# A change to a kernel

A Trainium2 kernel in Tile for eight cores. Each change is traced through the code before it is run; then its result is given, and at the end why.

## The inputs

From the reference program:

~~~python
kernel_name = 'mk_flamingo_gated_d1_seqx_r4_5069a5'
~~~

The reference program's inputs, by name, type and shape, before any split over the cores:

~~~text
x: bfloat16 [8, 512, 256]
ctx_1024: bfloat16 [8, 512, 256]
g_xattn: bfloat16 [1]
g_ffn: bfloat16 [1]
L0_xattn_Wq: bfloat16 [256, 256]
L0_xattn_Wkv: bfloat16 [32, 256]
L0_xattn_Wc: bfloat16 [256, 256]
L0_ffn_gate_w: bfloat16 [256, 8]
L0_ffn_w1: bfloat16 [8, 256, 1024]
L0_ffn_b1: bfloat16 [8, 1024]
L0_ffn_w2: bfloat16 [8, 1024, 256]
L0_ffn_b2: bfloat16 [8, 256]
~~~

## The kernel

This version passes the check below. Parts that the changes do not touch are left out, as marked.

~~~python
import contextlib
import concourse.bass as bass
import concourse.tile as tile
from concourse import mybir
from concourse.libnrt import PhysicalAddress
from concourse.replica_groups import get_dma_mask_from_physical, logical_to_physical_core_id
F32 = mybir.dt.float32
BF = mybir.dt.bfloat16
U32 = mybir.dt.uint32
AF = mybir.ActivationFunctionType
OP = mybir.AluOpType
AX = mybir.AxisListType
CAP = 96
GATHERED = (8, 4)
EPS = 1e-5
BANKS = {"L": 3, "S": 2, "O": 2, "V": 1, "E": 2}
def input_shard_spec():
    b = ("core_a", "core_b", "hbm")
    return {"x": (b, None, None), "ctx_1024": (b, None, None)}
def kernel(tc, ins, outs):
    nc = tc.nc
    out = outs[0]
    V, A, G, T, S = nc.vector, nc.scalar, nc.gpsimd, nc.tensor, nc.sync
    with (
        tc.sbuf_pool(name="cst", bufs=1) as cst,
        tc.sbuf_pool(name="wts", bufs=1) as wts,
        tc.sbuf_pool(name="act", bufs=1) as act,
        tc.sbuf_pool(name="wrk", bufs=4) as wrk,
        tc.sbuf_pool(name="exp", bufs=4) as exp,
        tc.sbuf_pool(name="lng", bufs=2) as lng,
        tc.sbuf_pool(name="min4", bufs=4) as min4,
        tc.psum_pool(name="ps", bufs=1) as ps,
        tc.tile_pool(name="dram", bufs=1, space=bass.MemoryType.DRAM) as dram,
        tc.manual_schedule(),
    ):
        def sb(shape, dt, name, pool=act, **k):
            return pool.tile(shape, dt, name=name, **k)
        phase = []
        def new_phase(name):
            if phase:
                phase.pop().close()
            st = contextlib.ExitStack()
            st.pool = st.enter_context(tc.psum_pool(name=name, bufs=1))
            phase.append(st)
        def pt(tag, shape, dt=F32, name=None):
            attention = tag == "S" and phase[0].pool.name == "psa"
            return (ps if tag in "OV" else phase[0].pool).tile(shape, dt, name=name or ("p" + tag), tag=tag,
                                                              bufs=1 if attention else BANKS[tag])
        new_phase("psp")
        x_sb = sb([128, 4, 256], BF, "x_sb")
        c_sb = sb([128, 4, 256], BF, "c_sb")
        wq = sb([128, 2, 256], BF, "wq")
        wkv = sb([32, 256], BF, "wkv")
        wc = sb([128, 2, 256], BF, "wc")
        gw = sb([128, 2, 8], BF, "gw")
        b1r = sb([64, 128], BF, "b1r")
        b2 = sb([8, 256], BF, "b2")
        gg = sb([128, 2], BF, "gg")
        tg = sb([128, 2], F32, "tg")
        tmp1 = sb([128, 1], F32, "tmp1")
        V.memset(tmp1[:], 0.0)
        cin = ins["ctx_1024"][0].rearrange("(p t) d -> p t d", t=4)
        S.dma_start(out=wq[:], in_=ins["L0_xattn_Wq"].rearrange("(k p) d -> p k d", p=128))
        A.dma_start(out=c_sb[:, 0:2, :], in_=cin[:, 0:2, :])
        S.dma_start(out=c_sb[:, 2:4, :], in_=cin[:, 2:4, :])
        A.dma_start(out=x_sb[:], in_=ins["x"][0].rearrange("(p t) d -> p t d", t=4))
        A.activation(tmp1[:], tmp1[:], AF.Exp)
        S.dma_start(out=wkv[:], in_=ins["L0_xattn_Wkv"][:, :])
        S.dma_start(out=wc[:], in_=ins["L0_xattn_Wc"].rearrange("(k p) d -> p k d", p=128))
        S.dma_start(out=gg[:, 0:1], in_=ins["g_xattn"][None, :].to_broadcast([128, 1]))
        S.dma_start(out=gg[:, 1:2], in_=ins["g_ffn"][None, :].to_broadcast([128, 1]))
        S.dma_start(out=gw[:], in_=ins["L0_ffn_gate_w"].rearrange("(k p) e -> p k e", p=128))
        S.dma_start(out=b1r[:], in_=ins["L0_ffn_b1"].rearrange("e (f p) -> (e f) p", p=128))
        S.dma_start(out=b2[:], in_=ins["L0_ffn_b2"][:, :])
        b2s = sb([CAP, 8, 256], BF, "b2s")
        S.dma_start(out=b2s[:], in_=ins["L0_ffn_b2"][None, :, :].to_broadcast([CAP, 8, 256]))
        w1s, w2s = [], []
        for e in range(8):
# ... lines 79 to 92 left out
        V.memset(mean[:], 1.0 / 256)
        G.affine_select(out=ident[:], in_=onesb[:], compare_op=OP.is_equal, fill=0.0, base=0,
                        pattern=[[-1, 128]], channel_multiplier=1)
        G.affine_select(out=tri0[:], in_=onesb[:], compare_op=OP.is_gt, fill=0.0, base=0,
                        pattern=[[1, 128]], channel_multiplier=-1)
        G.affine_select(out=tri[:], in_=tri0[:], compare_op=OP.not_equal, fill=-256.0, base=0,
                        pattern=[[-1, 128]], channel_multiplier=1)
        iota = sb([128, 256], BF, "iota", cst)
        G.iota(iota[:, 0:192], pattern=[[1, 192]], base=-256, channel_multiplier=0,
               allow_small_or_imprecise_dtypes=True)
        G.iota(iota[:, 192:256], pattern=[[1, 64]], base=-128, channel_multiplier=0,
               allow_small_or_imprecise_dtypes=True)
        iota8 = sb([128, 2, 2, 8], F32, "iota8", cst)
        G.iota(iota8[:], pattern=[[0, 4], [1, 8]], base=0, channel_multiplier=0,
               allow_small_or_imprecise_dtypes=True)
        base8 = sb([128, 2, 8], F32, "base8", cst)
        G.iota(base8[:], pattern=[[0, 2], [CAP, 8]], base=256, channel_multiplier=0,
               allow_small_or_imprecise_dtypes=True)
        hm = sb([128, 8], F32, "hm", cst)
        hmt = sb([128, 8], F32, "hmt", cst)
        G.affine_select(out=hmt[:], in_=onesf[:, 0:8], compare_op=OP.is_ge, fill=0.0, base=0,
                        pattern=[[-16, 8]], channel_multiplier=1)
        G.affine_select(out=hm[:], in_=hmt[:], compare_op=OP.is_ge, fill=0.0, base=15,
                        pattern=[[16, 8]], channel_multiplier=-1)
# ... lines 117 to 121 left out
        for hf in range(2):
# ... lines 123 to 126 left out
        def rstd_of(mv, n, name):
            rs = sb([128, n], F32, name + "rs")
            ve = sb([128, n], F32, name + "ve")
            G.tensor_scalar(ve[:], mv[:, :, 1], EPS, None, op0=OP.add)
            G.tensor_tensor(rs[:], ve[:], nhalf[:, 0:n], op=OP.pow)
            return rs
        def warm(tag, n):
            fill(pt(tag, [128, 512], name="warm"), n)
        def fill(bank, n):
            for i in range(n):
                T.matmul(bank[:], lhsT=onesb[:], rhs=onesb[:, None, :].to_broadcast([128, 4, 128]), start=True, stop=True)
# ... lines 138 to 144 left out
        for k in range(2):
            V.bn_aggr(mvqs[k][:], sts[k][:])
        for k in range(2):
            V.tensor_scalar(wqcs[k][:], wq[:, k, :], mvqs[k][:, 0:1], None, op0=OP.subtract)
        def transposes(src, tag):
            ps2 = [pt(tag, [128, 512], BF, name="tr") for d in range(2)]
            for d in range(2):
                for t in range(4):
                    T.transpose(ps2[d][:, t * 128:(t + 1) * 128], src[:, t, d * 128:(d + 1) * 128], ident[:])
            return ps2
        cT_ps = transposes(c_sb, "S")
        w_ps = pt("L", [128, 2, 288], BF, name="wkvq")
        for d in range(2):
            T.transpose(w_ps[:, d, 256:288], wkv[:, d * 128:(d + 1) * 128], ident[0:32, 0:32])
        for k in range(2):
            for d in range(2):
                T.transpose(w_ps[:, d, k * 128:(k + 1) * 128], wq[:, k, d * 128:(d + 1) * 128], ident[:])
        xr_ps = transposes(x_sb, "L")
        cTs = [sb([128, 512], BF, f"cT{d}") for d in range(2)]
        wqT = sb([128, 2, 256], BF, "wqT")
        wkvT = sb([128, 2, 144], BF, "wkvT")
        gks = [sb([128, 512], BF, f"gk{m}") for m in range(2)]
        xrs = [sb([128, 512], BF, f"xr{m}") for m in range(2)]
        g_ps = [pt("O", [128, 512]) for m in range(2)]
        mvs = [sb([128, 2, 2], F32, f"mv1_{hf}") for hf in range(2)]
        def stats1(t):
            st = sb([128, 6], F32, "st1", wrk)
            V.bn_stats(st[:], x_sb[:, t, :])
            V.bn_aggr(mvs[t // 2][:, t % 2, :], st[:])
        A.copy(cTs[0][:], cT_ps[0][:])
        V.tensor_copy(cTs[1][:], cT_ps[1][:])
        for m in range(2):
            for k in range(2):
                T.matmul(g_ps[m][:], lhsT=wqcs[k][:, m * 128:(m + 1) * 128], rhs=cTs[k][:], start=(k == 0), stop=(k == 1))
        A.copy(xrs[0][:], xr_ps[0][:])
        stats1(0)
        V.tensor_copy(xrs[1][:], xr_ps[1][:])
        stats1(1)
        A.copy(gks[0][:], g_ps[0][:])
        V.tensor_copy(gks[1][:], g_ps[1][:])
        stats1(2)
        A.copy(wkvT[:, :, 0:128].rearrange("p k (r i) -> p k r i", r=8),
               w_ps[:, :, None, 256:272].to_broadcast([128, 2, 8, 16]))
        A.copy(wkvT[:, :, 128:144], w_ps[:, :, 272:288])
        A.copy(wqT[:], w_ps[:, :, 0:256])
        rss = {}
        def rstd1(hf):
            rss[hf] = rstd_of(mvs[hf], 2, f"a{hf}")
# ... lines 193 to 199 left out
        def score(t, k):
            T.matmul(scs[t][:], lhsT=xrs[k][:, t * 128:(t + 1) * 128], rhs=gks[k][:], start=(k == 0), stop=(k == 1))
        def sign(t):
            V.tensor_reduce(nmxs[t][:], scs[t][:], axis=AX.X, op=OP.max, negate=(t < 3))
            if t == 3:
                V.tensor_scalar(sgns[t][:], scs[t][:], nmxs[t][:], 0.0, op0=OP.is_equal, op1=OP.add, accum_out=ssums[1][:])
                return
            A.activation(sgns[t][:], scs[t][:], AF.Sign, bias=nmxs[t][:], accum_out=ssums[t // 3][:, t % 3:t % 3 + 1])
        def tie(c):
            if c == 0:
                V.tensor_scalar(tiess[c][:], ssums[c][:], 512.0, None, op0=OP.add)
            with nc.allow_low_precision("0/1 row weights"):
                V.reciprocal(rws[c][:], (tiess if c == 0 else ssums)[c][:])
        kp = sb([128, 4, 128], BF, "kp")
        vp = sb([128, 4, 16], F32, "vp")
        kv_pss = []
        def kvproj(jj):
            kv_ps = pt("S", [128, 2, 256])
            for j in range(2):
                jb = jj * 2 + j
                for k in range(2):
                    T.matmul(kv_ps[:, j, 0:144], lhsT=cTs[k][:, jb * 128:(jb + 1) * 128], rhs=wkvT[:, k, :],
                             start=(j == 0 and k == 0), stop=(j == 1 and k == 1), skip_group_check=True)
            kv_pss.append(kv_ps)
        xhs = [sb([128, 2, 256], BF, f"xh{hf}") for hf in range(2)]
        def normx(t):
            hf, c = divmod(t, 2)
            V.tensor_scalar(xhs[hf][:, c, :], x_sb[:, t, :], mvs[hf][:, c, 0:1], rss[hf][:, c:c + 1],
                            op0=OP.subtract, op1=OP.mult)
        xTs = [sb([128, 2, 256], BF, f"xT{hf}") for hf in range(2)]
        qTs = [sb([128, 2, 256], BF, f"qT{hf}") for hf in range(2)]
        xTp = {}
        def xtrans(hf):
            xTp[hf] = pt("S", [128, 2, 2, 128], BF)
            for t in range(2):
                for d in range(2):
                    T.transpose(xTp[hf][:, d, t, :], xhs[hf][:, t, d * 128:(d + 1) * 128], ident[:])
        def qproj(hf):
            q_ps = pt("S", [128, 2, 256])
            for m in range(2):
                for k in range(2):
                    T.matmul(q_ps[:, m, :], lhsT=wqT[:, k, m * 128:(m + 1) * 128], rhs=xTs[hf][:, k, :],
                             start=(m == 0 and k == 0), stop=(m == 1 and k == 1), skip_group_check=True)
            if hf == 0:
                A.copy(qTs[hf][:], q_ps[:])
            else:
                V.tensor_copy(qTs[hf][:], q_ps[:])
        wcT = sb([128, 2, 256], BF, "wcT")
        b1T = sb([128, 64], F32, "b1T")
        gwc = sb([128, 2, 8], BF, "gwc")
        htg = sb([128, 2], F32, "htg")
        for t in range(4):
            for k in range(2):
                score(t, k)
            if t == 1:
                kvproj(0)
                kvproj(1)
        for jj in range(2):
            A.copy(kp[:, jj * 2:jj * 2 + 2, :], kv_pss[jj][:, :, 0:128])
            A.copy(vp[:, jj * 2:jj * 2 + 2, :], kv_pss[jj][:, :, 128:144])
        wcT_ps = pt("O", [128, 2, 256], BF)
        for k in range(2):
            for d in range(2):
                T.transpose(wcT_ps[:, d, k * 128:(k + 1) * 128], wc[:, k, d * 128:(d + 1) * 128], ident[:])
        b1_ps = pt("O", [128, 64], BF)
        T.transpose(b1_ps[:], b1r[:], ident[0:64, 0:64])
        warm("S", 7)
        for t in range(4):
            sign(t)
        A.activation(tg[:], gg[:], AF.Tanh)
        A.activation(wcT[:], wcT_ps[:], AF.Copy, scale=tg[:, 0:1])
        A.copy(b1T[:], b1_ps[:])
        tie(1)
        tie(0)
        normx(0)
        normx(1)
        cn_ps = pt("L", [128, 4])
        def counts(t):
            rw = rws[t // 3][:, t % 3:t % 3 + 1]
            if t < 3:
                T.matmul(cn_ps[:], lhsT=onesb[:], rhs=rw.to_broadcast([128, 4]), start=(t == 0), stop=False,
                         skip_group_check=True)
            for j in range(4):
                T.matmul(cn_ps[:, j:j + 1], lhsT=sgns[t][:, j * 128:(j + 1) * 128], rhs=rw,
                         start=False, stop=(j == 3 and t == 3), skip_group_check=True)
        for t in range(4):
            counts(t)
        xtrans(0)
# ... lines 288 to 304 left out
        for j in range(4):
            V.tensor_scalar(Ps[j][:], iota[:], rk[:, j:j + 1], None, op0=OP.is_equal)
        stats1(3)
        rstd1(1)
# ... lines 309 to 314 left out
        def kmask(r):
            a, b = 2 * r, 2 * r + 1
            V.tensor_scalar(ksts[r][:, 0:192], kTb[:, 0:192], hm[:, a:a + 1], None, op0=OP.mult)
            V.tensor_scalar(ksts[r][:, 192:384], kTb[:, 128:320], hm[:, b:b + 1], None, op0=OP.mult)
        V.tensor_copy(kTb[:, 0:192], kT_ps[:])
        A.activation(ksts[0][:, 192:256], kTb[:, 128:192], AF.Copy, scale=hm[:, 1:2])
        V.tensor_scalar(ksts[0][:, 0:192], kTb[:, 0:192], hm[:, 0:1], None, op0=OP.mult)
        V.tensor_copy(kTb[:, 192:320], kTb[:, 0:128])
        kmask(1)
        V.tensor_scalar(ksts[0][:, 256:384], kTb[:, 0:128], hm[:, 1:2], None, op0=OP.mult)
        kmask(2)
        kmask(3)
        vx = sb([128, 4, 17], BF, "vx")
        V.tensor_tensor(vx[:, :, 0:16], vp[:], cnt[:, :, None].to_broadcast([128, 4, 16]), op=OP.mult)
        V.tensor_copy(vx[:, :, 16], cnt[:])
        v0 = sb([128, 17], BF, "v0")
        def values():
            v_ps = pt("S", [128, 2, 17])
            for s in range(2):
                for j in range(4):
                    T.matmul(v_ps[:, s, :], lhsT=Ps[j][:, s * 128:(s + 1) * 128], rhs=vx[:, j, :],
                             start=(s == 0 and j == 0), stop=(s == 1 and j == 3), skip_group_check=True)
            V.tensor_copy(v0[:], v_ps[:, 0, :])
            V.tensor_copy(v1[0:64, 0:17], v_ps[0:64, 1, :])
            V.tensor_copy(v1[64:128, 17:34], v_ps[64:128, 1, :])
        def gates():
            gm_ps = pt("S", [128, 8])
            for k in range(2):
                T.matmul(gm_ps[:], lhsT=mean[:], rhs=gw[:, k, :], start=(k == 0), stop=(k == 1))
            V.tensor_tensor(gwc[:], gw[:], gm_ps[:, None, :].to_broadcast([128, 2, 8]), op=OP.subtract)
            V.tensor_scalar(htg[:, 0:1], tg[:, 1:2], 0.5, None, op0=OP.mult)
            V.tensor_scalar(htg[:, 1:2], tg[:, 1:2], -0.5, None, op0=OP.mult)
        o_bfs = [sb([128, 2, 2, 128], BF, f"o_bf{hf}") for hf in range(2)]
        oTs = [sb([128, 2, 2, 128], BF, f"oT{hf}") for hf in range(2)]
        opvs = {}
        exs = {}
        def qk(hf, kind, g):
            exs[hf, kind, g] = ex = sb([128, 2, 2, 256], BF, "ex", exp)
            if hf == g == 0 and kind == "A":
                lgs = [pt("OV"[r], [128, 2, 256], name="lg") for r in range(2)]
            else:
                lg = pt("E", [128, 2, 2, 256])
                lgs = [lg[:, r] for r in range(2)]
            for r in range(2):
                for j in range(2):
                    m = j if kind == "C" else "AB".index(kind)
                    keys = slice(256, 384) if kind == "C" else (slice(128, 256), slice(0, 128))[j]
                    T.matmul(lgs[r][:, j, :], lhsT=ksts[2 * g + r][:, keys], rhs=qTs[hf][:, m, :], start=(j == 0),
                             stop=(j == 1), skip_group_check=True)
            if hf == g == 0 and kind == "A":
                for r in range(2):
                    A.activation(ex[:, r], lgs[r][:], AF.Exp, scale=0.25)
            else:
                A.activation(ex[:], lg[:], AF.Exp, scale=0.25)
        def pv(hf, kind, g):
            if kind == "A" and g == 0:
                for m in range(2):
                    opvs[hf, m] = pt("VO"[m], [128, 2, 8, 17], name="opv")
            for r in (2 * g, 2 * g + 1):
                ex = exs[hf, kind, g][:, r - 2 * g]
                for t in range(2):
                    tt = slice(t * 128, (t + 1) * 128)
                    if kind == "C":
                        for m in range(2):
                            T.matmul(opvs[hf, m][:, t, 2 * r + 1, :], lhsT=ex[:, m, tt], rhs=v0[:], start=False,
                                     stop=(r == 3 and t == 1), skip_group_check=True)
                    else:
                        dst = opvs[hf, "AB".index(kind)][:, t, 2 * r:2 * r + 2, :]
                        T.matmul(dst, lhsT=ex[:, 0, tt], rhs=v1[:], start=(r == 0 and t == 0), stop=False,
                                 skip_group_check=True)
                        T.matmul(dst[:, 0, :], lhsT=ex[:, 1, tt], rhs=v0[:], start=False, stop=False,
                                 skip_group_check=True)
        def norm(hf, m):
            opv = opvs[hf, m]
            rec = sb([128, 2, 8], F32, "rec", wrk)
            V.reciprocal(rec[:], opv[:, :, :, 16])
            V.tensor_tensor(o_bfs[hf][:, m].rearrange("p t (h i) -> p t h i", h=8),
                            opv[:, :, :, 0:16], rec[:, :, :, None].to_broadcast([128, 2, 8, 16]), op=OP.mult)
        def otrans(hf):
            oT_ps = pt("S", [128, 2, 2, 128], BF)
            for m in range(2):
                for t in range(2):
                    T.transpose(oT_ps[:, m, t, :], o_bfs[hf][:, m, t, :], ident[:])
            V.tensor_copy(oTs[hf][:], oT_ps[:])
        accs = {}
        R = {}
        def outproj(hf, d):
            if d == 0:
                R[hf] = {"mv": [sb([128, 1, 2], F32, f"mv{hf}{t}") for t in range(2)], "rs": []}
                accs[hf] = pt("O" if hf < 2 else "V", [128, 2, 256], name=f"acc{hf}")
            for t in range(2):
                T.matmul(accs[hf][:, t, :], lhsT=oTs[hf][:, d, t, :], rhs=wcT[:, d, :], start=(d == 0 and t == 0),
                         stop=False, skip_group_check=True)
        def r_copy(hf):
            r = R[hf]
            r["xw"] = xw = sb([128, 2, 256], BF, f"xw{hf}")
            for t in range(2):
                V.tensor_tensor(xw[:, t, :], accs[hf][:, t, :], x_sb[:, hf % 2 * 2 + t, :], op=OP.add)
        def r_stats(hf, t):
            st = sb([128, 6], F32, "st2", wrk)
            V.bn_stats(st[:], R[hf]["xw"][:, t, :])
            V.bn_aggr(R[hf]["mv"][t][:, 0, :], st[:])
        def r_trans(hf):
            r = R[hf]
            r["x2T_ps"] = x2T_ps = pt("S", [128, 2, 2, 128], BF)
            for t in range(2):
                for d in range(2):
                    T.transpose(x2T_ps[:, d, t, :], r["xw"][:, t, d * 128:(d + 1) * 128], ident[:])
        def r_evac(hf):
            r = R[hf]
            r["x2T"] = x2T = sb([128, 2, 2, 128], BF, f"x2T{hf}")
            V.tensor_copy(x2T[:], r["x2T_ps"][:])
        def r_rstd(hf, t):
            R[hf]["rs"].append(rstd_of(R[hf]["mv"][t], 1, f"b{hf}{t}"))
# ... lines 429 to 444 left out
        def r_df(hf):
            r = R[hf]
            mx, eq = r["mx"], r["eq"]
            df0 = sb([128, 2], F32, f"df0{hf}")
            r["df"] = df = sb([128, 2], F32, f"df{hf}")
            G.tensor_tensor(df0[:], mx[:, :, 0], mx[:, :, 1], op=OP.subtract)
            G.tensor_tensor(eq[:, :, 1], r["Mb"][:], eq[:, :, 0], op=OP.subtract)
            for t in range(2):
                G.tensor_tensor(df[:, t:t + 1], df0[:, t:t + 1], r["rs"][t][:], op=OP.mult)
        def r_gate_exact(hf):
            r = R[hf]
# ... lines 456 to 468 left out
            r["eq"] = eq = sb([128, 2, 2, 8], BF, f"eq{hf}")
            V.tensor_tensor(eq[:], iota8[:], ix[:, :, 0:2, None].to_broadcast([128, 2, 2, 8]), op=OP.is_equal)
            r["Mb"] = Mb = sb([128, 2, 8], BF, f"Mb{hf}")
            V.tensor_tensor(Mb[:], eq[:, :, 0], eq[:, :, 1], op=OP.add)
            df = sb([128, 2], F32, f"df{hf}")
            for t in range(2):
                V.tensor_scalar(df[:, t:t + 1], mxs[t][:, 0:1], mxs[t][:, 1:2], r["rs"][t][:, 0:1],
                                op0=OP.subtract, op1=OP.mult)
            r["df"] = df
        def r_x2(hf, t):
            r = R[hf]
            if t == 0:
                r["x2"] = sb([128, 2, 256], BF, f"x2{hf}")
            x2 = r["x2"]
            if hf == 1:
                nb = sb([128, 1], F32, f"nb{hf}{t}")
                G.tensor_scalar(nb[:], r["mv"][t][:, :, 0], -1.0, None, op0=OP.mult)
                G.tensor_scalar(x2[:, t, :], r["xw"][:, t, :], nb[:], r["rs"][t][:], op0=OP.add, op1=OP.mult)
            else:
                V.tensor_scalar(x2[:, t, :], r["xw"][:, t, :], r["mv"][t][:, :, 0], r["rs"][t][:],
                                op0=OP.subtract, op1=OP.mult)
        def r_pos(hf):
            r = R[hf]
            pos_ps = pt("S", [128, 2, 8])
            T.matmul(pos_ps[:], lhsT=tri[:], rhs=r["Mb"][:], start=True, stop=False, skip_group_check=True)
            T.matmul(pos_ps[:, 1, :], lhsT=onesb[:], rhs=r["Mb"][:, 0, :], start=False, stop=True, skip_group_check=True)
            pos = sb([128, 2, 8], F32, f"pos{hf}")
            V.tensor_copy(pos[:], pos_ps[:])
            r["pos"] = pos
        def r_tanh(hf):
            r = R[hf]
            r["th"] = th = sb([128, 2], F32, f"th{hf}")
            A.activation(th[:], r["df"][:], AF.Tanh, scale=0.5)
            r["wt"] = wt = sb([128, 2, 2], F32, f"wt{hf}")
            A.activation(wt[:, :, 0], th[:], AF.Identity, bias=htg[:, 0:1], scale=htg[:, 0:1])
            A.activation(wt[:, :, 1], th[:], AF.Identity, bias=htg[:, 0:1], scale=htg[:, 1:2])
        def r_weights(hf):
            r = R[hf]
            wt = r["wt"]
            r["cw"] = cw = sb([128, 2, 2, 8], F32, f"cw{hf}")
            G.tensor_tensor(cw[:], r["eq"][:], wt[:, :, :, None].to_broadcast([128, 2, 2, 8]), op=OP.mult)
            cb = idcs[hf][:, 128:144].rearrange("p (t e) -> p t e", t=2)
            G.tensor_tensor(cb, cw[:, :, 0], cw[:, :, 1], op=OP.add)
        def r_rows(hf):
            r = R[hf]
            n = GATHERED[hf]
            s8 = sb([128, 2, 8], F32, f"s8{hf}")
            G.tensor_tensor(s8[:], R[hf]["pos"][:], base8[:], op=OP.add)
            r["sel"] = sel = sb([128, 2, 2, 8], F32, f"sel{hf}")
            for c in range(2):
                G.tensor_tensor(sel[:, :, c], r["eq"][:, :, c], s8[:], op=OP.mult)
            r["rows"] = rows = sb([128, 4], U32, f"rows{hf}")
            with nc.allow_low_precision("one nonzero integer of a row"):
                V.tensor_reduce(rows[:], sel[:, :, :, 0:n], axis=AX.X, op=OP.add)
            if n < 8:
                r["wr"] = sb([128, 4], F32, f"wr{hf}")
                V.tensor_reduce(r["wr"][:], r["cw"][:, :, :, 0:n], axis=AX.X, op=OP.add)
        def gather(hf, t):
            r = R[hf]
            for j in (2 * t, 2 * t + 1):
                r["yg", j] = sb([128, 256], BF, f"yg{hf}{j}")
                G.indirect_dma_start(out=r["yg", j][:], out_offset=None, in_=ydr[hf][:],
                                     in_offset=bass.IndirectOffsetOnAxis(ap=r["rows"][:, j:j + 1], axis=0))
        def weigh(hf, t):
            r = R[hf]
            w = r["wr"] if GATHERED[hf] < 8 else r["wt"][:].rearrange("p t c -> p (t c)")
            z0 = sb([128, 256], F32, "z0", lng)
            V.scalar_tensor_tensor(z0[:], r["yg", 2 * t][:], w[:, 2 * t:2 * t + 1], x_sb[:, 2 * hf + t, :], op0=OP.mult,
                                   op1=OP.add)
            z = sb([128, 256], F32, f"z{hf}{t}")
            V.scalar_tensor_tensor(z[:], r["yg", 2 * t + 1][:], w[:, 2 * t + 1:2 * t + 2], z0[:], op0=OP.mult, op1=OP.add)
            return z
        def r_bias1(hf):
            cT2_ps = pt("S", [8, 2, 128], BF)
            for t in range(2):
                T.transpose(cT2_ps[:, t, :], idcs[hf][:, 128 + 8 * t:136 + 8 * t], ident[:])
            R[hf]["cT2"] = cT2 = sb([8, 2, 128], BF, f"cT2{hf}")
            V.tensor_copy(cT2[:], cT2_ps[:])
        def r_bias2(hf):
            for t in range(2):
                T.matmul(accs[hf][:, t, :], lhsT=R[hf]["cT2"][:, t, :], rhs=b2[:], start=False, stop=False,
                         skip_group_check=True)
        xes, hs, pws, ys = {}, {}, {}, {}
        ydr = [dram.tile([GATHERED[hf] * CAP, 256], BF, name=f"ydr{hf}") for hf in range(2)]
        def gathered(i):
            return i % 8 < GATHERED[i // 8]
        Pes = {}
        def onehot(i):
            hf, e = divmod(i, 8)
            pos = R[hf]["pos"]
            Pes[i] = sb([128, 2, CAP], BF, "Pe", wrk)
            for t in range(2):
                V.tensor_scalar(Pes[i][:, t, :], iota[:, 0:CAP], pos[:, t, e:e + 1], None, op0=OP.is_equal)
        def dispatch(i):
            hf, e = divmod(i, 8)
            x2 = R[hf]["x2"]
            bank = pt("S", [128, 512])
            if i == 0:
                fill(bank, 1)
            xe_ps = bank[:, 0:2 * CAP].rearrange("p (d c) -> p d c", d=2)
            for d in range(2):
                for t in range(2):
                    T.matmul(xe_ps[:, d, :], lhsT=x2[:, t, d * 128:(d + 1) * 128], rhs=Pes[i][:, t, :],
                             start=(d == 0 and t == 0), stop=(d == 1 and t == 1), skip_group_check=True)
            xe = sb([128, 2, CAP], BF, "xe", wrk)
            V.tensor_copy(xe[:], xe_ps)
            xes[i] = xe
        def up(i, g):
            e = i % 8
            if g == 0:
                hs[i] = sb([128, 8, CAP], BF, "h", wrk)
            h = hs[i]
            bank = pt("L", [128, 512])
            h_ps = bank[:, 0:4 * CAP].rearrange("p (f c) -> p f c", f=4)
            for f4 in range(4):
                f = g * 4 + f4
                for k in range(2):
                    T.matmul(h_ps[:, f4, :], lhsT=w1s[e][:, k, f * 128:(f + 1) * 128], rhs=xes[i][:, k, :],
                             start=(f4 == 0 and k == 0), stop=(f4 == 3 and k == 1), skip_group_check=True)
            for f4 in range(4):
                f = g * 4 + f4
                A.activation(h[:, f, :], h_ps[:, f4, :], AF.Gelu, bias=b1T[:, e * 8 + f:e * 8 + f + 1])
        def slots(i):
            hf, e = divmod(i, 8)
            idc = idcs[hf]
            pT_ps = pt("S", [CAP, 264])
            T.matmul(pT_ps[:, 0:136], lhsT=Pes[i][:, 0, :], rhs=idc[:, 0:136], start=True, stop=False, skip_group_check=True)
            T.matmul(pT_ps[:, 128:264], lhsT=Pes[i][:, 1, :], rhs=idc[:, 136:272], start=False, stop=True, skip_group_check=True)
            pw = sb([CAP, 264], BF, "pw", wrk)
            ws = sb([CAP, 1], F32, "ws", wrk)
            V.tensor_copy(ws[:], pT_ps[:, 128 + e:129 + e])
            V.tensor_scalar(pw[:], pT_ps[:], ws[:, 0:1], None, op0=OP.mult)
            pws[i] = pw
        def down(i):
            e = i % 8
            y_ps = pt("V", [CAP, 256]) if i < 15 else pt("L", [CAP, 256])
            for f in range(8):
                T.matmul(y_ps[:], lhsT=hs[i][:, f, :], rhs=w2s[e][:, f, :], start=(f == 0), stop=(f == 7))
            y = sb([CAP, 256], BF, "y", wrk)
            if gathered(i):
                V.tensor_tensor(y[:], y_ps[:], b2s[:, e, :], op=OP.add)
                S.dma_start(out=ydr[i // 8][e * CAP:(e + 1) * CAP, :], in_=y[:])
                return
            V.tensor_tensor(y[:], y_ps[:], b2s[:, e, :], op=OP.add)
            ys[i] = y
        def combine(i, tiles=(0, 1)):
            hf, e = divmod(i, 8)
            acc = accs[hf]
            for t in tiles:
                T.matmul(acc[:, t, :], lhsT=pws[i][:, t * 136:t * 136 + 128], rhs=ys[i][:], start=False,
                         stop=(e == 7 and t == 1), skip_group_check=True)
        everys = [sb([128, 8, 256], BF, f"every{t}") for t in range(4)]
        out4 = out.rearrange("b (p t) d -> p b t d", t=4)
        mines = {}
        totals8 = []
        def mine(hf, t, source, z=None):
            mines[hf, t] = m = sb([128, 256], BF, "mine", min4)
            if z is None:
                V.tensor_copy(m[:], source[:, t, :])
            else:
                V.tensor_tensor(m[:], source[:, t, :], z[:], op=OP.add)
        def send(hf):
            for arm in tc.SwitchCoreId([mybir.EngineType.Pool]):
                rank = arm.logical % 8
                base = arm.logical - rank
                root = logical_to_physical_core_id(base, arm.node_id_4)
                pa = PhysicalAddress.from_phys(root, node_id=arm.node_id_4)
                masks = [get_dma_mask_from_physical(logical_to_physical_core_id(base + r, arm.node_id_4), root)
                         for r in range(8)]
                totals8.append(sum(bin(m).count("1") for m in masks))
                for t in range(2):
                    cc.remote_dma(everys[2 * hf + t][:, rank], mines[hf, t][:], remote_sem=cc.sems[2 * hf + t], pid=pa.pnc,
                                  routing_id=pa.rid, dma_engine_mask=masks[rank])
        def write(hf):
            with tc.If(pid == 0):
                for t in (2 * hf, 2 * hf + 1):
                    cc.wait_inc(cc.sems[t], totals8[-1], acquire=[everys[t][:]])
                    S.dma_start(out=out4[:, :, t, :], in_=everys[t][:])
# ... lines 647 to 649 left out
        vios = sb([128, 2, 12], BF, "vios")
        bad = sb([1, 1], mybir.dt.int32, "bad")
        kmax = sb([128, 1], F32, "kmax")
        qms = [sb([128, 2], F32, f"qm{hf}") for hf in range(2)]
        bprs = [sb([128, 2], BF, f"bpr{hf}") for hf in range(2)]
        def check_consts():
            G.tensor_copy(bd[:].rearrange("p (h i) -> p h i", h=8), hm[:, :, None].to_broadcast([128, 8, 16]))
            G.memset(thr[:, 0:2], 240.0)
            G.memset(thr[:, 2:10], CAP + 0.5)
            G.memset(thr[:, 10:11], 192.5)
        def check_bound(hf):
            if hf == 0:
                V.tensor_reduce(kmax[:], kTb[:, 0:192], axis=AX.X, op=OP.max, apply_absolute_value=True)
            V.tensor_reduce(qms[hf][:], qTs[hf][:], axis=AX.X, op=OP.max, apply_absolute_value=True)
            V.tensor_scalar(bprs[hf][:], qms[hf][:], kmax[:, 0:1], None, op0=OP.mult)
        def check_half(hf):
            c_ps = pt("S", [128, 11])
            T.matmul(c_ps[:, 0:2], lhsT=bd[:], rhs=bprs[hf][:], start=True, stop=False, skip_group_check=True)
            for t in range(2):
                T.matmul(c_ps[:, 2:10], lhsT=onesb[:], rhs=R[hf]["Mb"][:, t, :], start=False, stop=False, skip_group_check=True)
            for j in range(4):
                T.matmul(c_ps[:, 10:11], lhsT=onesb[:], rhs=mskb[:, j:j + 1], start=False, stop=(j == 3), skip_group_check=True)
            ct = sb([128, 1], F32, "ct", wrk)
            V.tensor_tensor(vios[:, hf, 0:11], c_ps[:], thr[:, 0:11], op=OP.is_gt)
            V.tensor_reduce(ct[:], c_ps[:, 2:10], axis=AX.X, op=OP.add)
            V.tensor_scalar(vios[:, hf, 11:12], ct[:], 512.5, None, op0=OP.is_gt)
        def check_all():
            v_ps = pt("S", [1, 24])
            T.matmul(v_ps[:], lhsT=onesb[:, 0:1], rhs=vios[:], start=True, stop=True)
            badf = sb([1, 1], F32, "badf")
            V.tensor_reduce(badf[:], v_ps[:], axis=AX.X, op=OP.max)
            V.tensor_scalar(bad[:], badf[:], 1.0, None, op0=OP.min)
        def long_way():
# ... lines 683 to 688 left out
            for j in range(4):
                mb = sb([128, 128], BF, "mb", lng)
                V.tensor_scalar(mb[:], onesb[:], mskf[:, j:j + 1], None, op0=OP.mult)
                T.matmul(nm_ps[:, j * 128:(j + 1) * 128], lhsT=mb[:], rhs=ident[:], start=(j == 0), stop=(j == 3),
                         skip_group_check=True)
            negm = sb([128, 512], F32, "negm")
            V.tensor_scalar(negm[:], nm_ps[:], 1.0, 1e30, op0=OP.subtract, op1=OP.mult)
            for hf in range(2):
                o_bfs.append(sb([128, 2, 2, 128], BF, f"o_long{hf}"))
                oTs.append(sb([128, 2, 2, 128], BF, f"oT_long{hf}"))
                idcs.append(sb([128, 272], BF, f"idc_long{hf}"))
            for h in range(8):
                kh = sb([128, 512], BF, "kh", lng)
                V.tensor_scalar(kh[:], k8[:], hm[:, h:h + 1], None, op0=OP.mult)
                for hf in range(2):
                    for m in range(2):
                        for t in range(2):
                            lg = pt("L", [128, 512])
                            T.matmul(lg[:], lhsT=qTs[hf][:, m, t * 128:(t + 1) * 128], rhs=kh[:], start=True, stop=True)
                            lm = sb([128, 512], F32, "lm", lng)
                            V.tensor_tensor(lm[:], lg[:], negm[:], op=OP.add)
                            nmx = sb([128, 1], F32, "lnmx", lng)
                            V.tensor_reduce(nmx[:], lm[:], axis=AX.X, op=OP.max, negate=True)
                            nm4 = sb([128, 1], F32, "lnm4", lng)
                            V.tensor_scalar(nm4[:], nmx[:], 0.25, None, op0=OP.mult)
                            p = sb([128, 512], BF, "lp", lng)
                            A.activation(p[:], lm[:], AF.Exp, scale=0.25, bias=nm4[:])
# ... lines 716 to 725 left out
                            V.tensor_scalar(o_bfs[2 + hf][:, m, t, h * 16:(h + 1) * 16], po[:, 0:16], rec[:, 0:1], None,
                                            op0=OP.mult)
            for hf in (2, 3):
                otrans(hf)
# ... lines 730 to 752 left out
                total = sb([128, 2, 256], F32, f"tot{hf}")
                V.tensor_tensor(total[:], accs[hf][:], x_sb[:, hf % 2 * 2:hf % 2 * 2 + 2, :], op=OP.add)
                for e in range(8):
                    h = sb([128, 8, 256], BF, "lh", lng, bufs=1)
# ... lines 757 to 762 left out
                    for t in range(2):
                        y_ps = pt("L", [128, 256])
                        for f in range(8):
                            T.matmul(y_ps[:], lhsT=h[:, f, t * 128:(t + 1) * 128], rhs=w2s[e][:, f, :],
                                     start=(f == 0), stop=(f == 7))
                        V.scalar_tensor_tensor(total[:, t, :], y_ps[:], cf[:, t, e:e + 1], total[:, t, :],
                                               op0=OP.mult, op1=OP.add)
                totals.append(total)
        def nothing():
            pass
        stack = contextlib.ExitStack()
# ... lines 774 to 777 left out
        def xq(hf):
            V.tensor_copy(xTs[hf][:], xTp[hf][:].rearrange("p d t c -> p d (t c)"))
        extras = {0: (nothing, lambda: (xtrans(1), xq(1))), 1: (nothing, lambda: (gates(), check_consts())),
                  2: (nothing, lambda: qproj(1)), 3: (nothing, lambda: check_bound(0)),
                  5: (nothing, lambda: (norm(0, 0), norm(0, 1))), 6: (nothing, lambda: (otrans(0), check_bound(1))),
                  7: (lambda: (outproj(0, 0), outproj(0, 1), r_copy(0)), lambda: (r_stats(0, 0), r_rstd(0, 0))),
                  8: (nothing, lambda: (r_trans(0), r_evac(0), r_stats(0, 1), r_rstd(0, 1))), 9: (nothing, nothing),
                  10: (nothing, lambda: r_gate(0)), 11: (lambda: (r_x2(0, 0), r_pos(0)), nothing)}
        normx(2)
        qk(*units[1])
        values()
        normx(3)
        for u in range(12):
            before, after = extras.get(u, (nothing, nothing))
            if u < 10 and u != 5:
                qk(*units[u + 2])
# ... lines 794 to 797 left out
            after()
        A.activation(tmp1[:], tmp1[:], AF.Gelu)
        onehot(0)
        r_x2(0, 1)
        onehot(1)
        r_df(0)
        new_phase("psf")
        dispatch(0)
        dispatch(1)
        norm(1, 0)
        zs = {}
        def z(hf, t):
            zs[hf, t] = weigh(hf, t)
        rest = {0: (nothing, nothing, lambda: norm(1, 1)),
                1: (nothing, nothing, lambda: (otrans(1), r_tanh(0), r_weights(0))),
                2: (nothing, lambda: (check_half(0), outproj(1, 0)), lambda: (outproj(1, 1), r_copy(1))),
                3: (nothing, lambda: (r_stats(1, 0), r_stats(1, 1), r_rstd(1, 0), r_rstd(1, 1)), nothing),
                4: (nothing, lambda: r_trans(1), lambda: (r_evac(1), r_x2(1, 0), r_x2(1, 1), r_rows(0))),
                5: (nothing, nothing, lambda: r_gate(1)),
                6: (nothing, lambda: (r_pos(1), r_df(1)), lambda: (onehot(8), check_half(1), r_tanh(1),
                                                                  r_weights(1))),
                7: (nothing, lambda: (onehot(9), check_all()), lambda: r_rows(1)),
                8: (nothing, nothing, lambda: (gather(0, 0), gather(0, 1))),
                12: (nothing, nothing, lambda: (gather(1, 0), z(0, 0))),
                13: (lambda: mine(0, 0, accs[0], zs[0, 0]), nothing, lambda: z(0, 1)),
                14: (lambda: (mine(0, 1, accs[0], zs[0, 1]), send(0), gather(1, 1), write(0)), nothing, nothing),
                15: (nothing, nothing, lambda: z(1, 0))}
        def items(a, b):
            for i in range(a, b):
                before, middle, after = rest.get(i, (nothing,) * 3)
                up(i, 0)
                up(i, 1)
                if i >= 2 and not gathered(i - 2):
                    combine(i - 2)
                before()
                if 0 < i < 15:
                    dispatch(i + 1)
                if i < 14 and (i + 2) % 8 not in (0, 1):
                    onehot(i + 2)
                middle()
                if not gathered(i):
                    slots(i)
                if i >= 1:
                    down(i - 1)
                after()
        items(0, 8)
        engines = [mybir.EngineType.PE, mybir.EngineType.Activation, mybir.EngineType.DVE, mybir.EngineType.Pool,
                   mybir.EngineType.SP]
        bad_r = nc.values_load(bad[0:1, 0:1], engines=engines, min_val=0, max_val=1)
        with tc.If(bad_r == 0, preferred_fallthrough_block=True) as cond:
            items(8, 16)
            down(15)
            combine(14)
            for t in range(2):
                combine(15, (t,))
                if t == 1:
                    z(1, 1)
                mine(1, t, accs[1], zs[1, t])
            send(1)
            write(1)
        with cond.Else():
            long_way()
            for hf in range(2):
                for t in range(2):
                    mine(hf, t, totals[hf])
                send(hf)
                write(hf)
        stack.close()
        phase.pop().close()
~~~

## The check

Each version is built for the chip and then run in the instruction-level simulator with its race detector on. The run must end, and the outputs must be finite and agree with the reference within bounds. A version can fail by a data race, a semaphore race, a deadlock, NaN or inf, wrong values, a read of memory that it has not written, or a refusal by the build. The simulator fills memory that was never written with NaN and refuses most reads of bytes that still belong to an earlier tile. Tile gives a tile its slot at its first write; tiles of one tag take their slots in the order in which the code first writes them, while other ready work may be reordered; a deadlock over slots is found when the kernel is built. The race detector takes semaphore waits and drains, with what follows from them, as order. Queue order serves between TensorE's matmuls and transposes, except in the row-tile case below; on another engine it does not order a compute instruction's write after an earlier compute instruction's read, whatever the distance. It also counts as data races, when nothing orders them, two engines on one PSUM bank and 32-partition quadrant, reads included; two matmuls from different row tiles of one tiling mode into one bank and quadrant; and two Pool instructions in which different Q7 cores both read or both write the same 16 partitions, the cores being counted from each operand's start partition. A wait on an engine's compute instruction covers its earlier compute instructions. Most reads of SBUF or PSUM bytes last written under another tensor's name are refused, padding included.

## Change 1, to the kernel above

~~~diff
--- before.py
+++ after.py
@@ -13,7 +13,7 @@
 CAP = 96
 GATHERED = (8, 4)
 EPS = 1e-5
-BANKS = {"L": 3, "S": 2, "O": 2, "V": 1, "E": 2}
+BANKS = {"L": 3, "S": 2, "O": 1, "A": 1, "V": 1, "E": 2}
 def input_shard_spec():
     b = ("core_a", "core_b", "hbm")
     return {"x": (b, None, None), "ctx_1024": (b, None, None)}
@@ -44,7 +44,7 @@
             phase.append(st)
         def pt(tag, shape, dt=F32, name=None):
             attention = tag == "S" and phase[0].pool.name == "psa"
-            return (ps if tag in "OV" else phase[0].pool).tile(shape, dt, name=name or ("p" + tag), tag=tag,
+            return (ps if tag in "OVA" else phase[0].pool).tile(shape, dt, name=name or ("p" + tag), tag=tag,
                                                               bufs=1 if attention else BANKS[tag])
         new_phase("psp")
         x_sb = sb([128, 4, 256], BF, "x_sb")
@@ -165,7 +165,7 @@
         wkvT = sb([128, 2, 144], BF, "wkvT")
         gks = [sb([128, 512], BF, f"gk{m}") for m in range(2)]
         xrs = [sb([128, 512], BF, f"xr{m}") for m in range(2)]
-        g_ps = [pt("O", [128, 512]) for m in range(2)]
+        g_ps = [pt("OA"[m], [128, 512]) for m in range(2)]
         mvs = [sb([128, 2, 2], F32, f"mv1_{hf}") for hf in range(2)]
         def stats1(t):
             st = sb([128, 6], F32, "st1", wrk)
@@ -261,7 +261,7 @@
         for k in range(2):
             for d in range(2):
                 T.transpose(wcT_ps[:, d, k * 128:(k + 1) * 128], wc[:, k, d * 128:(d + 1) * 128], ident[:])
-        b1_ps = pt("O", [128, 64], BF)
+        b1_ps = pt("A", [128, 64], BF)
         T.transpose(b1_ps[:], b1r[:], ident[0:64, 0:64])
         warm("S", 7)
         for t in range(4):
@@ -351,7 +351,7 @@
         def qk(hf, kind, g):
             exs[hf, kind, g] = ex = sb([128, 2, 2, 256], BF, "ex", exp)
             if hf == g == 0 and kind == "A":
-                lgs = [pt("OV"[r], [128, 2, 256], name="lg") for r in range(2)]
+                lgs = [pt("AV"[r], [128, 2, 256], name="lg") for r in range(2)]
             else:
                 lg = pt("E", [128, 2, 2, 256])
                 lgs = [lg[:, r] for r in range(2)]
@@ -401,7 +401,7 @@
         def outproj(hf, d):
             if d == 0:
                 R[hf] = {"mv": [sb([128, 1, 2], F32, f"mv{hf}{t}") for t in range(2)], "rs": []}
-                accs[hf] = pt("O" if hf < 2 else "V", [128, 2, 256], name=f"acc{hf}")
+                accs[hf] = pt("A" if hf < 2 else "VO"[hf % 2], [128, 2, 256], name=f"acc{hf}")
             for t in range(2):
                 T.matmul(accs[hf][:, t, :], lhsT=oTs[hf][:, d, t, :], rhs=wcT[:, d, :], start=(d == 0 and t == 0),
                          stop=False, skip_group_check=True)
@@ -533,9 +533,12 @@
             r = R[hf]
             w = r["wr"] if GATHERED[hf] < 8 else r["wt"][:].rearrange("p t c -> p (t c)")
             z0 = sb([128, 256], F32, "z0", lng)
-            V.scalar_tensor_tensor(z0[:], r["yg", 2 * t][:], w[:, 2 * t:2 * t + 1], x_sb[:, 2 * hf + t, :], op0=OP.mult,
-                                   op1=OP.add)
-            z = sb([128, 256], F32, f"z{hf}{t}")
+            V.scalar_tensor_tensor(z0[:], r["yg", 2 * t][:], w[:, 2 * t:2 * t + 1], (x_sb[:, 2 + t, :] if hf else r["xw"][:, t, :]),
+                                   op0=OP.mult, op1=OP.add)
+            if hf == 0:
+                z = mines[hf, t] = sb([128, 256], BF, "mine", min4)
+            else:
+                z = sb([128, 256], F32, f"z{hf}{t}")
             V.scalar_tensor_tensor(z[:], r["yg", 2 * t + 1][:], w[:, 2 * t + 1:2 * t + 2], z0[:], op0=OP.mult, op1=OP.add)
             return z
         def r_bias1(hf):
@@ -548,7 +551,7 @@
             for t in range(2):
                 T.matmul(accs[hf][:, t, :], lhsT=R[hf]["cT2"][:, t, :], rhs=b2[:], start=False, stop=False,
                          skip_group_check=True)
-        xes, hs, pws, ys = {}, {}, {}, {}
+        xes, hs, pws, ys, mines = {}, {}, {}, {}, {}
         ydr = [dram.tile([GATHERED[hf] * CAP, 256], BF, name=f"ydr{hf}") for hf in range(2)]
         def gathered(i):
             return i % 8 < GATHERED[i // 8]
@@ -558,7 +561,8 @@
             pos = R[hf]["pos"]
             Pes[i] = sb([128, 2, CAP], BF, "Pe", wrk)
             for t in range(2):
-                V.tensor_scalar(Pes[i][:, t, :], iota[:, 0:CAP], pos[:, t, e:e + 1], None, op0=OP.is_equal)
+                (V if i in (0, 1, 2, 8, 9) else G).tensor_scalar(Pes[i][:, t, :], iota[:, 0:CAP], pos[:, t, e:e + 1], None,
+                                                                 op0=OP.is_equal)
         def dispatch(i):
             hf, e = divmod(i, 8)
             x2 = R[hf]["x2"]
@@ -601,7 +605,7 @@
             pws[i] = pw
         def down(i):
             e = i % 8
-            y_ps = pt("V", [CAP, 256]) if i < 15 else pt("L", [CAP, 256])
+            y_ps = pt("VO"[i % 2], [CAP, 256])
             for f in range(8):
                 T.matmul(y_ps[:], lhsT=hs[i][:, f, :], rhs=w2s[e][:, f, :], start=(f == 0), stop=(f == 7))
             y = sb([CAP, 256], BF, "y", wrk)
@@ -619,7 +623,6 @@
                          stop=(e == 7 and t == 1), skip_group_check=True)
         everys = [sb([128, 8, 256], BF, f"every{t}") for t in range(4)]
         out4 = out.rearrange("b (p t) d -> p b t d", t=4)
-        mines = {}
         totals8 = []
         def mine(hf, t, source, z=None):
             mines[hf, t] = m = sb([128, 256], BF, "mine", min4)
@@ -818,10 +821,9 @@
                                                                   r_weights(1))),
                 7: (nothing, lambda: (onehot(9), check_all()), lambda: r_rows(1)),
                 8: (nothing, nothing, lambda: (gather(0, 0), gather(0, 1))),
-                12: (nothing, nothing, lambda: (gather(1, 0), z(0, 0))),
-                13: (lambda: mine(0, 0, accs[0], zs[0, 0]), nothing, lambda: z(0, 1)),
-                14: (lambda: (mine(0, 1, accs[0], zs[0, 1]), send(0), gather(1, 1), write(0)), nothing, nothing),
-                15: (nothing, nothing, lambda: z(1, 0))}
+                11: (nothing, nothing, lambda: z(0, 0)),
+                12: (nothing, nothing, lambda: (z(0, 1), send(0), gather(1, 0), gather(1, 1), write(0))),
+                15: (nothing, lambda: z(1, 0), nothing)}
         def items(a, b):
             for i in range(a, b):
                 before, middle, after = rest.get(i, (nothing,) * 3)
@@ -834,9 +836,9 @@
                     dispatch(i + 1)
                 if i < 14 and (i + 2) % 8 not in (0, 1):
                     onehot(i + 2)
-                middle()
                 if not gathered(i):
                     slots(i)
+                middle()
                 if i >= 1:
                     down(i - 1)
                 after()
~~~

### Trace

1. Hunks in order.
   - `BANKS`: tag O goes from 2 buffers to 1, and a new tag A has 1.
   - `pt`: tag A is routed to pool `ps`.
   - `g_ps`: O and A. `b1_ps`: A.
   - `qk`: the two first logits tiles go to A and V.
   - `outproj`: accs 0 and 1 go to A, acc 2 to V, acc 3 to O.
   - `weigh`: for half 0 it adds `xw` instead of `x_sb` and writes a bf16 "mine" tile.
   - `mines` is created earlier.
   - `onehot`: Pool for all i except 0, 1, 2, 8, 9.
   - `down`: V and O alternate; 15 no longer uses L.
   - `rest`: z(0,t), send(0), gather(1,·), write(0) and z(1,0) move.
   - `items`: `slots` now precedes `middle`.

2. PSUM space. `ps` held O 2 + V 1 = 3 banks and now holds O + A + V = 3. In the first and last phases L 3 + S 2 make 8 in all. In "psa", E is 2 tiles of 4 KiB (4 banks) and S is 1 by the `attention` test, so 8 again. No growth.

3. Do accs 0 and 1 fit in one A bank? Tile gives slots at first write, so acc1's first matmul, `outproj(1, 0)` in item 2's middle, must follow the last access of acc0.
   - acc0 is written by `outproj(0, 0)` and `outproj(0, 1)` in unit 7, then read by `r_copy(0)` in the same entry.
   - Its earlier late readers were `mine(0, 0, accs[0], ...)` and `mine(0, 1, ...)`; both are removed.
   - `combine` runs only for `not gathered(i)`. With `GATHERED[0]` = 8, items 0 to 7 never touch acc0; items 12 to 15 use acc1.
   - No printed caller runs `r_bias2`.
   The holder is therefore finished before item 2. acc1's first matmul has start=True, which clears the whole bank's written bits for the four quadrants; acc0 is no longer wanted there.

4. The rest of A's chain: g_ps[1] (read by `V.tensor_copy(gks[1][:], g_ps[1][:])`), b1_ps (read by `A.copy(b1T[:], b1_ps[:])`), the unit 0 logits (read by Exp), acc0, acc1. Each reader depends only on earlier work, so no tile waits on something behind itself.

5. O with a single slot: g_ps[0], wcT_ps, opvs[0,1], opvs[1,1], then odd `down` tiles. wcT_ps is read by the scaled Copy before attention. Is opvs[1,1] first written before opvs[0,1] is normalised? opvs[·,0] already uses the single V bank in the same order, with `norm(0, 0), norm(0, 1)` together after unit 5. The pv call sits in left-out lines 794-797, but `pv` first writes opvs[·,0] in an A unit and opvs[·,1] only in the B unit after it, so O needs no more than V already required. Uses of O in the left-out lines cannot be settled from the print.

6. `down` trips. down(0) in item 1 takes V; opvs[1,0] was read by `norm(1, 0)` before `items`. down(1) in item 2 takes O; opvs[1,1] was read by `norm(1, 1)` in item 0's after. A middle trip, down(7) in item 8, takes O after the y_ps of 5 was added into `y`. down(15) takes O after down(13). Each y_ps is evacuated inside `down`, so alternation leaves no holder.

7. Else branch. acc2 takes V and acc3 takes O, neither holding a live tile: down(6) and down(5) were evacuated before the If. The left-out parts of `long_way` are not guessed at; the printed totals add reads `accs[hf]` per half.

8. `weigh(0, t)`. `xw` is written by `r_copy(0)` as acc + x_sb in bf16, with its own name and one buffer, and nothing rewrites it. So z = y·w + y·w + xw, the same sum that `mine` formed as acc + (x + ...). The extra rounding of xw is one bf16 step on a value whose result is stored as bf16 anyway. Operands are all SBUF, starting at partition 0. `w` for half 0 is `wt`, fp32, written by `r_tanh(0)` in item 1.

9. The "mine" slots. min4 has 4: z(0,0), z(0,1), mine(1,0), mine(1,1) in the If, four more in the Else. The count is as before. `mines[hf, t] = sb(...)` is set before `send(0)` reads it: item 11 sets (0,0), item 12 sets (0,1) and then sends. Nothing calls `mine(0, ·)` in the If any more, and the dictionary exists before the first call.

10. Could z(0,0) at item 11 read an unwritten yg? `gather(0, 0), gather(0, 1)` run in item 8's after, after down(7) wrote the last 96 rows of ydr[0]. All four yg tiles come from there; Tile tracks the DRAM dependency and waits on completion.

11. Gathers of half 1 in item 12's after. ydr[1] has 4·96 = 384 rows from items 8 to 11; down(11) runs as down(i-1) in item 12, before after(). `rows` comes from `r_rows(1)` in item 7. A pair whose expert is not gathered sums to row 0, which is written, with weight zero in `wr`. z(1,0) in item 15's middle and z(1,1) later follow both gathers.

12. Does the earlier `write(0)` block anyone's progress? Core 0 waits for totals8 increments, which each core's `send(0)` raises. send(0) precedes write(0) in the same entry and depends on none of the arrivals that write(0) waits for. The S queue's last y DMA, for item 11, was issued before it; the gathers also stand ahead of the wait. Items 13 to 15 issue no S DMA. No cycle. Semaphore counts and targets are unchanged.

13. `onehot` on Pool. Output `Pe`, input `iota` and scalar `pos` are all SBUF, since `pos` is a copied fp32 tile; the Trainium skill's bar on GpSimd touching PSUM is not met. Pointer-scalar `G.tensor_scalar` already runs in `r_x2(1)`. Is `is_equal` legal there? The Trainium skill does not list ALU operations for it; nothing printed forbids it. All operands start at partition 0 over 128 partitions, so each Q7 core keeps its own 16 and no cross-core overlap arises. Integers up to 256 in magnitude are exact in bf16, so equality gives the same 0/1.

14. Pe ordering. First trip: onehot(2) in item 0 on V, used by dispatch(2) in item 1. Middle: onehot(7) in item 5 on Pool follows r_x2(1) and r_rows(0), which need no result of dispatch(7). Later: onehot(11) in item 9 queues behind gather(0), which waits for y 7's DMA; that needs down(7) in item 8, not dispatch(11) in item 10. Last: onehot(15) in item 13 queues behind send(0) and gather(1), both fed by work up to item 12; dispatch(15) is in item 14. Slot reuse with 4 buffers is freed by slots(i-2) or dispatch. No cycle.

15. `slots` before `middle` matters only where both exist, item 15: slots(15) reads Pe 15 and idcs[1], z(1,0) touches neither. Independent.

16. Weighing. No printed line gives a race, cycle, unwritten read or wrong sum. The riskiest new access is acc1 taking acc0's bank; it is closed by `r_copy(0)` in unit 7 with no combine for half 0. Remaining doubt lies in `is_equal` on Pool and left-out users of O. The forecast is a pass.

Verdict before the run: it passes the check (chance of passing: 85 in 100).

### Result

The version passed the check.

## Why change 1 passed

A near version deadlocked:

~~~text
concourse.bass_interp.DeadlockException: Deadlock detected!
Tile acc2_5537 (needed by I-5538, InstMatmult from kernel.py::406) is waiting for a slot of tag 'A' of pool 'ps' (bufs=1); all of that tag's slots are held by acc1_980.
If the tiles on a line above must be live at the same time, raise bufs= for their tag or give some of them another tag.
Core 0, ins I-5539, InstMatmult from kernel.py::406 deadlocked waiting for instruction I-5538, InstMatmult from kernel.py::406 to start in instruction I-5539
Core 0, ins I-5540, InstMatmult from kernel.py::406 deadlocked waiting for instruction I-5538, InstMatmult from kernel.py::406 to start in instruction I-5540
[cut]
~~~

From that version to this one:

~~~diff
--- before.py
+++ after.py
@@ -402,5 +402,5 @@
             if d == 0:
                 R[hf] = {"mv": [sb([128, 1, 2], F32, f"mv{hf}{t}") for t in range(2)], "rs": []}
-                accs[hf] = pt("A", [128, 2, 256], name=f"acc{hf}")
+                accs[hf] = pt("A" if hf < 2 else "VO"[hf % 2], [128, 2, 256], name=f"acc{hf}")
             for t in range(2):
                 T.matmul(accs[hf][:, t, :], lhsT=oTs[hf][:, d, t, :], rhs=wcT[:, d, :], start=(d == 0 and t == 0),
~~~

The single A bank is where the change could most easily have broken. The rule comes from the message: a tag with `bufs=1` has one slot, and a new tile waits until the holder is released. Two handovers matter.

The first is acc0 to acc1. It holds because half 0 no longer reads acc0 late: `weigh` adds `r["xw"][:, t, :]`, and the two `mine(0, ...)` calls are gone from `rest`, so `r_copy(0)` is acc0's last printed reader, before `outproj(1, 0)`.

The second is in the Else arm, where accs 2 and 3 are created. The line is `accs[hf] = pt("A" if hf < 2 else "VO"[hf % 2], ...)`. acc1 still holds A there, as the near version's message shows: the If arm accumulates into it in `combine` and reads it in `mine(1, t, accs[1], zs[1, t])`, and at the Else it has not been released.

The near version wrote `pt("A", ...)` for every half. Its message says acc2 waits for tag A of pool `ps` while acc1 holds the only slot, and its printed part names no other tile. With the passing line acc2 takes V and acc3 takes O, whose `down` tiles were evacuated by the `y` add. Tile found that deadlock while building, so the near version gave no program.

On a chip. No chip run of this version is shown, and a pass in the simulator leaves that open.

The trace in hindsight. The forecast was right. Steps 3 and 7 decided it. Step 7 found that V and O hold no live tile at the Else, but did not state that acc1 still holds A there, which is the near version's fault.

Step 12's "Items 13 to 15 issue no S DMA" holds: `down(i - 1)` there handles 12 to 14, which are not gathered, and `write(1)` comes only after the items.

Step 5 rested on left-out lines for the `pv` call, and step 13 on a guess about `is_equal` on Pool; the pass settles both for the build and the simulator only.

To carry over. When tiles of a tag are cut to one buffer, list every tile of that tag in both arms of a branch, and check that each holder's last reader comes before the next tile's first write, counting a tile from before the branch that the If arm uses as still held in the Else.
